# A change to a kernel

A Trainium2 kernel in raw Bass. Each change is traced through the code before it is run; then its result is given, and at the end why.

## The inputs

The reference program's inputs, by name, type and shape:

~~~text
x: float32 [3125, 128]
src: int32 [53125]
dst: int32 [53125]
edge_attr_32: float32 [53125, 32]
L0_gnn_W: float32 [128, 128]
L0_gnn_att: float32 [256]
L0_gnn_bias: float32 [128]
L1_gnn_Wq: float32 [128, 128]
L1_gnn_bq: float32 [128]
L1_gnn_Wk: float32 [128, 128]
L1_gnn_bk: float32 [128]
L1_gnn_Wv: float32 [128, 128]
L1_gnn_bv: float32 [128]
L1_gnn_We: float32 [32, 8]
L1_gnn_be: float32 [8]
L1_gnn_Wo: float32 [128, 128]
L1_gnn_bo: float32 [128]
L1_gnn_gamma: float32 [128]
L1_gnn_beta: float32 [128]
~~~

## The kernel

This version passes the check below. Parts that the changes do not touch are left out, as marked.

~~~python
from contextlib import ExitStack
import concourse.bass as bass
from concourse import mybir
F32 = mybir.dt.float32
BF16 = mybir.dt.bfloat16
I32 = mybir.dt.int32
ALU = mybir.AluOpType
ACT = mybir.ActivationFunctionType
AX = mybir.AxisListType
NODES, EDGES, F, ED, H = 3125, 53125, 128, 32, 8
DH = F // H
P = 128
BN = 125
BLOCKS = NODES // BN
TILES = -(-EDGES // P)
FULL = EDGES // P
REST = EDGES - FULL * P
GV = P // H
GROUPS = -(-(TILES + BLOCKS - 1) // GV)
VISITS = GROUPS * GV
# ... lines 21 to 25 left out
QV = 4
VP = 112
VK = VISITS // VP
GK = VP // GV
SLOT = DH + 2
W0 = F + H
W1 = 2 * F
ROW = 2 * P + 2
ATTR_C = 16
AG = -(-TILES // ATTR_C)
PAD_DST = 4000
BIG = float(2 ** 100)
LOW = -BIG
# ... lines 39 to 44 stand in the diff
def gnn_kernel(nc, x, src, dst, edge_attr, w0, att, bias0, wq, bq, wk, bk, wv, bv, we, be, wo, bo, gamma,
               beta, out):
    ctx = ExitStack()
    def sb(name, shape, dt=F32):
        return ctx.enter_context(nc.sbuf_tensor(name, shape, dt))
    def sem(name):
        return ctx.enter_context(nc.semaphore(name))
    def wait(eng, s, value):
        if not isinstance(value, int) or value > 0:
            if isinstance(s, Signal):
                eng.wait_ge(s.s, s.base + value)
            else:
                eng.wait_ge(s, value)
    with ctx:
        edge_rows = nc.dram_tensor("edge_rows", (TILES + 1, ROW), I32, kind="Internal").ap()
# ... lines 60 to 63 left out
        xs = sb("xs", [BN, BLOCKS, F])
        hn = sb("hn", [BN, BLOCKS, F])
        h0b = sb("h0b", [P, VISITS * H])
        h0 = h0b[0:BN, 0:BLOCKS * W0].rearrange("p (b f) -> p b f", f=W0)
        ebias = h0b[:, 0:VISITS * H].rearrange("p (v h) -> p v h", h=H)
        nd = sb("nd", [BN, BLOCKS, 2 * H])
        nd3 = sb("nd3", [BN, BLOCKS, 3, 2 * H], BF16)
        acc = sb("acc", [BN, BLOCKS, H * SLOT])
# ... lines 72 to 74 left out
        G = sb("G", [P, UNROLL, GV, W1])
# ... lines 76 to 79 left out
        work2 = G[0:BN, :, :, :].rearrange("p u v f -> p (u v f)")[:, BLOCKS * F:2 * BLOCKS * F].rearrange(
            "p (b f) -> p b f", f=F)
        bias_v = G[0:VP, :, :, :].rearrange("p u v f -> p (u v f)")[:, 8192:8192 + VK * P * H].rearrange(
            "p (k e h) -> p k e h", k=VK, h=H)
        rows_i = G[0:VP, :, :, :].rearrange("p u v f -> p (u v f)")[:, 0:VK * ROW].bitcast(I32).rearrange(
            "p (k r) -> p k r", k=VK)
        S = sb("S", [P, UNROLL, GV, BN])
        ST_ = sb("ST", [P, GV, P])
        ST = ST_[0:BN, :, :]
        ST_b = ST_[0:BN, :, :].rearrange("p v e -> p (v e)").bitcast(BF16)[:, 0:GV * P].rearrange("p (v e) -> p v e", v=GV)
        PV = sb("PV", [P, GV, H, SLOT])
# ... lines 91 to 95 left out
        def views(tensor, start, shapes):
            made, at = [], start
            for parts, shape, dt in shapes:
                size = 1
                for d in shape:
                    size *= d
                v = tensor[0:parts, at:at + size]
                if dt is not F32:
                    v = v.bitcast(dt)
                names = "abc"[:len(shape)]
                made.append(v.rearrange(f"p ({' '.join(names)}) -> p {' '.join(names)}", **dict(zip(names, shape)))
                            if len(shape) > 1 else v)
                at += size
# ... lines 109 to 117 stand in the diff
            (BN, (6, BLOCKS * H), F32), (VP, (VK, ROW), F32)))
        nst = nst_.rearrange("p k (b h) -> p k b h", h=H)
        pen = sb("pen", [P, GROUPS, P + 1], BF16)
        pcur = sb("pcur", [P, UNROLL, P + 1], BF16)
        idx_all = sb("idx_all", [P, VISITS + UNROLL * GV], I32)
        idx_stage = sb("idx_stage", [P, UNROLL, GV], I32)
# ... lines 124 to 144 left out
        attrT = sb("attrT", [P, QV * P])
        ident = sb("ident", [P, P])
        ones = sb("ones", [P, P])
# ... lines 148 to 156 stand in the diff
        Hsel = sb("Hsel", [P, H])
        E0 = sb("E0", [P, H])
        pad_i = sb("pad_i", [1, 2, P + 2], I32)
        FL = sb("FL", [TILES // QV, 2, QV])
        vstat = sb("vstat", [VP, 10, VK])
        tidx = sb("tidx", [VP, VK], I32)
        chain_b = sb("chain_b", [VP, 2, VK, H])
        w0n = sb("w0n", [F, F])
        attc = sb("attc", [P, 2])
        attblk = sb("attblk", [P, 2 * H])
        WA = sb("WA", [P, F + 2 * H])
        Wqkv = sb("Wqkv", [P, 3 * F])
        Wo = sb("Wo", [P, F])
        WeBD = sb("WeBD", [P, QV, H])
# ... lines 171 to 191 stand in the diff
        s_penfree = sem("pen_bank_free")
        s_idx0 = sem("first_indices")
        s_watt, s_wps, s_wc = sem("att_blocks"), sem("weights_products"), sem("weights_ready")
        s_tab = [sem("table0_out"), sem("table1_out")]
        s_ebout, s_ebin, s_ebt, s_ebe = sem("bias_rows_out"), sem("bias_rows_in"), sem("bias_transposed"), sem("bias_copied")
        s_ebfin = sem("bias_complete")
        s_out = sem("out_written")
        s_self, s_hp, s_kvb, s_hrelu, s_xbeta, s_norm, s_res = (sem(n) for n in (
# ... lines 200 to 206 stand in the diff
                         carry=GROUPS, u_done=GROUPS, hop2=GROUPS, cc_mul=GROUPS, cc_done=GROUPS, f_done=GROUPS,
                         m_done=GROUPS, dd_ready=2 * GROUPS, p_ready=GROUPS, ps_ready=GROUPS, pT=GROUPS, pcols=GROUPS,
                         pv_ready=QUARTERS, mm_done=SUMMED, acc_added=SUMMED, df=2 * GROUPS, r8_ready=GROUPS,
# ... lines 210 to 212 left out
        class Layer:
            def __init__(self, n):
                self.sem = {k: sem(f"{k}_{n}") for k in NODE_SEMS} | loop_sem
                self.base = {k: (n == 1) * v for k, v in LOOP_SEMS.items()}
            def __getitem__(self, k):
                return Signal(self.sem[k], self.base.get(k, 0))
        L = [Layer(0), Layer(1)]
# ... lines 220 to 223 left out
        NODE_SEMS = NODE_SEMS[:5]
# ... lines 225 to 245 left out
        def attr_done(q):
            return min(q + 1, AG) if isinstance(q, int) else q + 1
        def restages(g):
# ... lines 249 to 263 stand in the diff
                         dst[FULL * P - 1:EDGES].rearrange("(a c) -> a c", a=1)).then_inc(s_er, 16)
            sp.dma_start(edge_rows[0:1, P:P + 1], pad_i[0:1, 0, P:P + 1]).then_inc(s_er, 16)
            sp.dma_start(edge_rows[FULL:FULL + 1, REST:P], pad_i[0:1, 0, 0:P - REST]).then_inc(s_er, 16)
# ... lines 267 to 277 stand in the diff
                wait(sp, L[0]["feat_out"], n + 1)
                sp.dma_start(table0_v[:, b0:b0 + nb, :], h0[:, b0:b0 + nb, :]).then_inc(s_tab[0], 16)
            sp.wait_ge(s_tail, 32)
            sp.wait_ge(s_penfree, -(-GROUPS // 3))
            def step(g, u, i, new, mid, old):
                if not has_attr(g, new):
                    return
                wait(sp, a_T, g - UNROLL + 1)
                to = attr_in[:, u, :]
                for lo, hi in ((0, 112), (112, 127)):
                    sp.dma_start(to[lo:hi, :],
                                 bass.AP(tensor=edge_attr.tensor, offset=lo * TILES * ED + g * (ATTR_C * ED),
                                         ap=[[TILES * ED, hi - lo], [1, ATTR_C * ED]])).then_inc(s_attr[u], 16)
# ... lines 291 to 311 left out
        def _(pool):
            n = [0]
            Rep4 = Rep.rearrange("p r (v h) -> p r v h", h=H)
            def then(ins):
                n[0] += 1
                ins.then_inc(s_pool, 1)
                pool.wait_ge(s_pool, n[0])
            pool.memset(pad_i[0:1, 0, 0:P], 0).then_inc(s_pool, 1)
            pool.memset(pad_i[0:1, 0, P:P + 2], -1).then_inc(s_pool, 1)
            pool.memset(pad_i[0:1, 1, :], PAD_DST).then_inc(s_pool, 1)
            pool.memset(ones[:, :], 1.0).then_inc(s_pool, 1)
            n[0] = 4
            then(pool.memset(dst_nat, NODES - 1))
            pool.sem_inc(s_const, 1)
            pool.memset(ident[:, :], 0.0).then_inc(s_pool, 1)
            pool.memset(HselT[:, :, :], 0.0).then_inc(s_pool, 1)
            pool.memset(Rep, 0.0).then_inc(s_pool, 1)
            n[0] += 3
# ... lines 330 to 338 stand in the diff
                                    base=0, pattern=[[0, H]], channel_multiplier=1))
            pool.sem_inc(s_const, 1)
            then(pool.affine_select(out=HselT[:, :, :], in_=HselT[:, :, :], compare_op=ALU.not_equal, fill=1.0,
                                    base=0, pattern=[[0, GV], [-1, H]], channel_multiplier=1))
            then(pool.affine_select(out=Rep4, in_=Rep4, compare_op=ALU.not_equal, fill=1.0,
                                    base=0, pattern=[[-GV, GK], [-1, GV], [0, H]], channel_multiplier=1))
            for t, w, k in ((headmask, H, DH), (Vsel, GV, H)):
                then(pool.affine_select(out=t[:, :], in_=ones[:, 0:w], compare_op=ALU.is_ge, fill=0.0,
                                        base=0, pattern=[[-k, w]], channel_multiplier=1))
                then(pool.affine_select(out=t[:, :], in_=t[:, :], compare_op=ALU.is_ge, fill=0.0,
                                        base=k - 1, pattern=[[k, w]], channel_multiplier=-1))
            pool.sem_inc(s_const, 1)
            pool.wait_ge(s_er, 160)
            pool.wait_ge(s_tidx, 1)
# ... lines 353 to 358 stand in the diff
                    wait(pool, s["idx_staged"], g - (UNROLL - 1))
                    for j in range(new):
                        wait(pool, s["pv_ready"], 4 * (g - UNROLL) + j + 1)
                        pool.sem_inc(s_go, 1)
                        for v in range(QV * j, QV * j + QV):
                            pool.indirect_dma_start(
                                G[:, u, v, 0:w], None, table,
                                bass.IndirectOffsetOnAxis(ap=idx_stage[:, u, v:v + 1], axis=0)
# ... lines 367 to 383 left out
            for b0, nb in CHUNKS:
                wait(pool, L[1]["kv_copied"], b0 + nb)
                pool.tensor_tensor(kv[:, b0:b0 + nb, :], kv[:, b0:b0 + nb, :],
                                   rowv[:, 2:4, :].rearrange("p k f -> p (k f)").unsqueeze(1).to_broadcast([BN, nb, 2 * F]),
                                   ALU.add).then_inc(s_kvb, 1)
            pool.wait_ge(s_tab[1], 16 * len(CHUNKS))
            pool.wait_ge(s_ebt, VK * H)
# ... lines 391 to 393 left out
            for n, (b0, nb) in enumerate(CHUNKS):
                b = slice(b0, b0 + nb)
                pool.wait_ge(s_norm, n + 1)
# ... lines 397 to 414 stand in the diff
            act.wait_ge(s_vte, 2)
            act.activation(idx_stage[:, :, :].rearrange("p u v -> p (u v)"), idx_all[:, 0:UNROLL * GV], ACT.Copy).then_inc(s_idx0, 1)
            act.wait_ge(s_vt, 3)
            for k, w in enumerate((H * SLOT, F, 3 * 2 * H)):
                act.activation(offs[k], ex[0][0:1, 0:VISITS], ACT.Copy, scale=float(w)).then_inc(s_vte, 1)
            act.wait_ge(s_vt, 4)
            for k in range(2):
                to = chain_pen[:, k, :].rearrange("p (g v) -> p g v", v=GV)
                act.activation(to[:, :, ::-1] if k else to, bank[4 + k][0:H, 0:VISITS].rearrange("p (g v) -> p g v", v=GV),
                               ACT.Copy, scale=BIG).then_inc(s_vte, 1)
            act.wait_ge(s_vt, 5)
            act.activation(first_lid[:, :], sm[0:H, 256:256 + GROUPS], ACT.Copy).then_inc(s_vte, 1)
            def deviations(s, c, source, scrap):
                wait(act, s["xc"], c + 1)
                b0, nb = CHUNKS[c]
                for b in range(b0, b0 + nb):
                    last = act.activation(scrap[:, b, :], source[:, b, :], ACT.Square, bias=st[:, 1, b:b + 1],
                                          accum_out=st[:, 2, b:b + 1])
                last.then_inc(s.sem["sq"], 1)
            def root(s, c):
                wait(act, s["var"], c + 1)
                b0, nb = CHUNKS[c]
                act.activation(st[:, 4, b0:b0 + nb], st[:, 3, b0:b0 + nb], ACT.Sqrt).then_inc(s.sem["std"], 1)
            def transposed(s, n, used, count, rectify=True):
                wait(act, s["hT_ps"], n + 1)
# ... lines 440 to 465 stand in the diff
                wait(act, s_penfree, c - 1)
                act.activation(prod[:, c % 2, 0:ng * (P + 2)], ms[c % 2][:, 0:ng * (P + 2)], ACT.Copy,
                               scale=BIG).then_inc(s_pene, 1)
            def layer(n):
                s = L[n]
                pen_f = pen[:, :, :].rearrange("p g e -> p (g e)")
                def evac(g, j):
                    wait(act, s["t_done"], 4 * g + j + 1)
                    wait(act, s["expanded"], 4 * (g - 1) + j + 1)
                    act.activation((ST if n else ST_b)[:, QV * j:QV * j + QV, :],
                                   tp[j % 2][0:BN, :].rearrange("p (v e) -> p v e", v=QV), ACT.Copy).then_inc(s.sem["st_ready"], 1)
# ... lines 477 to 540 left out
                        act.activation(kv[:, b, :], feat_bank(b)[0:BN, F:3 * F], ACT.Copy).then_inc(L[1].sem["kv_copied"], 1)
# ... lines 542 to 546 left out
            def msgs_transposed(n):
# ... lines 548 to 550 left out
                act.activation(HT[:, n % 2, 0:nb * BN], tp[n % 2][:, 0:nb * BN], ACT.Copy).then_inc(s_fTe, 1)
            msgs_transposed(0)
            msgs_transposed(1)
            for k in range(len(CHUNKS) + 1):
                if k + 2 < len(CHUNKS):
                    msgs_transposed(k + 2)
                if k < len(CHUNKS):
                    deviations(F_, k, hn, work3)
                if k:
                    root(F_, k - 1)
        @block.tensor
# ... lines 562 to 578 stand in the diff
                last = pe.transpose(tp[0][:, VP * k:VP * k + VP], rows_f[:, k, 0:P], iv)
            last.then_inc(s_vt, 1)
            pe.wait_ge(s_vlid, 1)
            for k in range(VK):
                last = pe.transpose(tp[1][:, VP * k:VP * k + VP], lid_v[:, k, :], iv)
            last.then_inc(s_vt, 1)
            for k in range(VK):
                last = pe.matmul(ex[0][0:1, VP * k:VP * k + VP], vstat[:, 5, k:k + 1], iv, start=True, stop=True)
            last.then_inc(s_vt, 1)
            for m in range(2):
                for k in range(VK):
                    last = pe.matmul(bank[4 + m][0:H, VP * k:VP * k + VP],
                                     chain_b[:, m, k, :], iv, start=True, stop=True)
# ... lines 592 to 614 stand in the diff
                wait(pe, s_pene, c - 1)
                for g in range(3 * c, min(3 * c + 3, GROUPS)):
                    last = pe.matmul(ms[c % 2][:, (g % 3) * (P + 2):(g % 3 + 1) * (P + 2)],
                                     Rep[:, g % GK, :], rows_f[:, g // GK, P:ROW],
                                     start=True, stop=True)
                last.then_inc(s_pent, 1)
            def layer(n):
# ... lines 622 to 624 left out
                def one_hot_T(g, u, j):
                    wait(pe, s["S_ready"], 4 * g + j + 1)
                    wait(pe, s["st_ready"], 4 * g + j - 1)
                    for k in range(QV):
                        last = pe.transpose(tp[j % 2][0:BN, k * P:k * P + P], S[:, u, QV * j + k, :], ident[:, :])
# ... lines 630 to 657 left out
                def step(g, u, i, new, mid, old):
# ... lines 659 to 717 left out
                    if n == 0 and has_attr(g, new):
                        pe.wait_ge(s_attr[u], 48 * (i + 1))
                        wait(pe, a_Te, g)
                        for k in range(QV):
                            last = pe.transpose(ex[1][:, k * P:k * P + P], attr_in[:, u, k * P:k * P + P], ident[:, :])
                        last.then_inc(a_T, 1)
                    if mid:
# ... lines 725 to 728 left out
                        pe.transpose(sT[:, 2 * P:3 * P], EP[:, 0, :], ident[:, :]).then_inc(s.sem["pT"], 1)
                        wait(pe, s["r8_ready"], q + 1)
                        wait(pe, s["ohf_ready"], q + 1)
                        pe.matmul(sm[0:BN, 128:128 + H], OHF[:, :], R8[:, :], start=True, stop=True).then_inc(s.sem["al_mm"], 1)
                    if 2 * old > 7:
                        sums(g, u, 7)
                    if n == 0 and has_attr(g, new):
                        wait(pe, a_Te, g + 1)
                        wait(pe, a_out, g)
                        wait(pe, s["al_ready"], g)
                        for k in range(QV):
                            last = pe.matmul(sm[:, 256 + 32 * k:256 + 32 * k + 32], attrT[:, k * P:k * P + P],
# ... lines 741 to 747 stand in the diff
            for n, (b0, nb) in enumerate(CHUNKS):
                transposes(L[1], n, b0, nb)
                wait(pe, L[1]["hT"], n + 1)
                for k in range(nb):
                    wait(pe, L[1]["feat_out"], m - FEAT_BANKS + 1)
                    pe.matmul(feat_bank(m)[0:BN, 0:3 * F], HT[:, n % 2, k * BN:k * BN + BN], Wqkv[:, :],
                              start=True, stop=True).then_inc(L[1].sem["feat_done"], 1)
                    m += 1
            wait(pe, L[1]["feat_out"], BLOCKS)
            pe.wait_ge(s_ebin, 16 * VK)
# ... lines 758 to 762 left out
            for n, (b0, nb) in enumerate(CHUNKS):
                pe.wait_ge(s_fin_on, n + 1)
                wait(pe, s_fTe, n - 1)
                for k in range(nb):
                    last = pe.transpose(tp[n % 2][:, k * BN:k * BN + BN], work2[:, b0 + k, :], ident[0:BN, 0:BN])
                last.then_inc(s_fT, 1)
                pe.wait_ge(s_fTe, n + 1)
                wait(pe, s_fh, n - 1)
                for k in range(nb):
                    last = pe.matmul(ex[n % 2][0:BN, k * F:k * F + F], HT[:, n % 2, k * BN:k * BN + BN], Wo[:, :],
                                     start=True, stop=True)
                last.then_inc(s_fo, 1)
        @block.vector
        def _(ve):
            n_v = [0]
            def then(ins):
                n_v[0] += 1
# ... lines 780 to 829 stand in the diff
                ve.tensor_scalar(st[:, 1, b], st[:, 0, b], -1.0 / F, None, op0=ALU.mult).then_inc(s.sem["xc"], 1)
            def variance(s, c):
                b = slice(CHUNKS[c][0], sum(CHUNKS[c]))
                wait(ve, s["sq"], c + 1)
                ve.tensor_scalar(st[:, 3, b], st[:, 2, b], 1.0 / F, 1e-5, op0=ALU.mult, op1=ALU.add).then_inc(s.sem["var"], 1)
            def normalise(s, c, source, to):
                b0, nb = CHUNKS[c]
                wait(ve, s["std"], c + 1)
                then(ve.reciprocal(st[:, 5, b0:b0 + nb], st[:, 4, b0:b0 + nb]))
                for b in range(b0, b0 + nb):
# ... lines 840 to 872 stand in the diff
            ve.scalar_tensor_tensor(nd[:, :, H:2 * H], nst[:, 0, :, :], SLOPE, nst[:, 0, :, :], op0=ALU.mult,
                                    op1=ALU.max).then_inc(s_v, 1)
            n_v[0] += 1
            ve.wait_ge(s_v, n_v[0])
            then(ve.tensor_copy(nd3[:, :, 0, :], nd[:, :, :]))
            then(ve.tensor_tensor(nd[:, :, :], nd[:, :, :], nd3[:, :, 0, :], ALU.subtract))
# ... lines 879 to 884 stand in the diff
                d = prod[:, c % 2, 0:ng * (P + 2)].rearrange("p (g e) -> p g e", g=ng)
                ve.tensor_tensor(pen[:, 3 * c:3 * c + ng, :], d[:, :, 0:P + 1], d[:, :, 1:P + 2], ALU.subtract).then_inc(s_penfree, 1)
            ve.wait_ge(s_penfree, -(-GROUPS // 3))
            ve.wait_ge(s_vte, 8)
            ve.wait_ge(s_bz, 16)
            then(ve.tensor_tensor(xs[:, :, :], xs[:, :, :], rowv[:, 0, :].unsqueeze(1).to_broadcast([BN, BLOCKS, F]), ALU.add))
            def layer(n):
                s = L[n]
                k = 2 - n
                acc_f = acc[:, :, :].rearrange("p b f -> p (b f)")
# ... lines 895 to 1157 left out
                        ve.tensor_tensor(q_sb[:, b, :], feat_bank(b)[0:BN, 0:F], rowv[:, 1, :], ALU.add).then_inc(L[1].sem["feat_out"], 1)
# ... lines 1159 to 1193 left out
_OUTS = [((3125, 128), 'float32')]
# ... lines 1195 to 1210 left out
    got = tuple(r.results[0][f"out_{i}_dram"] for i in range(len(_OUTS)))
    return got[0]
~~~

## The check

Each version is built for the chip and then run in the instruction-level simulator with its race detector on. The run must end, and the outputs must be finite and agree with the reference within bounds. A version can fail by a data race, a semaphore race, a deadlock, NaN or inf, wrong values, a read of memory that it has not written, or a refusal by the build. The simulator fills memory that was never written with NaN and refuses most reads of bytes that still belong to an earlier tile.

## Change 1, to the kernel above

~~~diff
--- before.py
+++ after.py
@@ -39,6 +39,9 @@
 SLOPE = 0.2
 CHUNKS = [(s, min(3, BLOCKS - s)) for s in range(0, BLOCKS, 3)]
 FEAT_BANKS = 4
+FAR = 10000.0
+ROWS_AT = 6
+X_PARTS = [(0, 1), (1, 3), (3, 6), (6, len(CHUNKS))]
 class Signal:
     def __init__(self, s, base):
         self.s, self.base = s, base
@@ -109,9 +112,9 @@
             return made
         S_flat = S[:, :, :, :].rearrange("p k v n -> p (k v n)")
         work3 = S_flat[0:BN, 0:BLOCKS * F].rearrange("p (b f) -> p b f", f=F)
-        dst_nat, ge, vend, vtmp, lid_v, FLB_, cmpb, iota_i = views(S_flat, 0, (
-            (TILES // QV, (QV * P,), I32), (BLOCKS - 1, (2, TILES), F32), (VP, (TILES,), F32), (VP, (2, TILES), F32),
-            (VP, (VK, P), F32), (TILES // QV, (2 * QV, BLOCKS - 1), F32), (VP, (VK, BLOCKS - 1), F32), (P, (P,), I32)))
+        dst_nat, before_, below, cuts, lid_v, cmpb, iota_i = views(S_flat, 0, (
+            (TILES // QV, (QV * P,), I32), (TILES // QV, (2 * (BLOCKS - 1), QV), F32), (TILES // QV, (2, BLOCKS - 1), F32),
+            (VP, (7, BLOCKS - 1), F32), (VP, (VK, P), F32), (VP, (3 * VK, BLOCKS - 1), F32), (P, (P,), I32)))
         HT, Rep = views(ST_[:, :, :].rearrange("p v e -> p (v e)"), 0, (
             (P, (2, 3 * BN), F32), (VP, (GK, GV * H), F32)))
         nst_, rows_f = views(PV[:, :, :, :].rearrange("p v h k -> p (v h k)"), 0, (
@@ -148,9 +151,8 @@
         iota_n = sb("iota_n", [P, P])
         thr_row = sb("thr_row", [P, BLOCKS - 1])
         thr_i = sb("thr_i", [P, BLOCKS - 1], I32)
-        thr_col = sb("thr_col", [P, 1])
         vcol = sb("vcol", [VP, VK])
-        vcol_i = sb("vcol_i", [VP, VK + 1], I32)
+        vcol_i = sb("vcol_i", [VP, VK], I32)
         headmask = sb("headmask", [P, H])
         Vsel = sb("Vsel", [P, GV])
         HselT = sb("HselT", [H, GV, H])
@@ -171,21 +173,25 @@
         rowv = sb("rowv", [BN, 7, F])
         be_r = sb("be_r", [P, H])
         st = sb("st", [BN, 6, BLOCKS])
+        halves = sb("halves", [BN, BLOCKS, 6])
+        mv = sb("mv", [BN, BLOCKS, 2])
+        eps = sb("eps", [BN, 2])
         bank = [ctx.enter_context(nc.psum_tensor(f"bank{i}", [P, 512], F32)) for i in range(8)]
         tp = bank[0:2]
         ex = bank[2:4]
         ms = bank[4:6]
         sT = bank[6]
         sm = bank[7]
-        s_dst, s_x, s_w, s_pad, s_er, s_bz = (sem(n) for n in (
-            "dst_in", "x_in", "weights_in", "pads_out", "edge_rows_out", "bias_pad_out"))
+        s_dst, s_w0, s_w, s_er, s_bz, s_acc0, s_eps = (sem(n) for n in (
+            "dst_in", "first_weights_in", "weights_in", "edge_rows_out", "bias_pad_out", "sums_cleared", "eps_set"))
+        s_x = [sem(f"x_in{k}") for k in range(len(X_PARTS))]
         s_tail = sem("attr_tail_out")
         s_attr = [sem(f"attr_in{k}") for k in range(UNROLL)]
         s_rows = sem("rows_in")
         s_const = sem("constants")
         s_pool = sem("pool_done")
         s_v = sem("vector_done")
-        s_fl, s_flT, s_ge, s_diff = sem("firsts_lasts"), sem("firsts_lasts_rows"), sem("block_steps"), sem("steps_summed")
+        s_fl, s_cuts = sem("tiles_below"), sem("tiles_below_summed")
         s_tidx, s_rowsf, s_vlid = sem("tile_index"), sem("rows_as_float"), sem("visit_ids")
         s_vt, s_vte = sem("visit_transposes"), sem("visit_copies")
         s_pent, s_pene = sem("pen_spread"), sem("pen_copied")
@@ -200,7 +206,8 @@
             "loop_sums", "loop_messages", "keys_values_complete", "h_rectified", "x_plus_beta",
             "normalised", "result"))
         s_go = sem("quarters_gathered")
-        NODE_SEMS = ("xc", "sq", "var", "std", "hn", "hT_ps", "hT", "feat", "feat_out", "feat_done", "kv_copied")
+        NODE_SEMS = ("xc", "sq", "var", "std", "hn", "hT_ps", "hT", "feat", "feat_out", "feat_done", "kv_copied",
+                     "halves", "inverse", "scales")
         LOOP_SEMS = dict(S_ready=QUARTERS, t_done=QUARTERS, st_ready=QUARTERS, expanded=QUARTERS, qk_done=0,
                          score_parts=GROUPS, scores_ready=GROUPS, es_ready=GROUPS, scoreT=GROUPS, esT_ready=GROUPS,
                          smax_ready=GROUPS, edge_scans=2 * GROUPS, rh_ready=GROUPS, hop1=GROUPS, x_done=GROUPS,
@@ -249,15 +256,20 @@
             return not (isinstance(g, int) and g + UNROLL >= GROUPS)
         @block.sync
         def _(sp):
+            x_v = x.rearrange("(b p) f -> p b f", p=BN)
+            def load_x(k):
+                b0, b1 = CHUNKS[X_PARTS[k][0]][0], sum(CHUNKS[X_PARTS[k][1] - 1])
+                sp.dma_start(xs[:, b0:b1, :], x_v[:, b0:b1, :]).then_inc(s_x[k], 16)
+            load_x(0)
+            load_x(1)
             sp.wait_ge(s_const, 1)
             a = 96 * QV * P
             sp.dma_start(dst_nat[0:96, :], dst[0:a].rearrange("(p c) -> p c", p=96)).then_inc(s_dst, 16)
             b = 103 * QV * P
             sp.dma_start(dst_nat[96:103, :], dst[a:b].rearrange("(p c) -> p c", c=QV * P)).then_inc(s_dst, 16)
             sp.dma_start(dst_nat[103:104, 0:EDGES - b], dst[b:EDGES].rearrange("(a c) -> a c", a=1)).then_inc(s_dst, 16)
-            sp.dma_start(edge_rows[0:FULL, 0:P], src[0:FULL * P].rearrange("(t c) -> t c", c=P)).then_inc(s_er, 16)
-            sp.dma_start(edge_rows[1:FULL, P:ROW],
-                         bass.AP(tensor=dst.tensor, offset=P - 1, ap=[[P, FULL - 1], [1, P + 2]])).then_inc(s_er, 16)
+            load_x(2)
+            load_x(3)
             sp.dma_start(edge_rows[0:1, P + 1:ROW], dst[0:P + 1].rearrange("(a c) -> a c", a=1)).then_inc(s_er, 16)
             sp.dma_start(edge_rows[FULL:FULL + 1, 0:REST], src[FULL * P:EDGES].rearrange("(a c) -> a c", a=1)).then_inc(s_er, 16)
             sp.dma_start(edge_rows[FULL:FULL + 1, P:P + 1 + REST],
@@ -267,11 +279,19 @@
             sp.dma_start(edge_rows[FULL + 1:FULL + 2, 0:P], pad_i[0:1, 0, 0:P]).then_inc(s_er, 16)
             sp.dma_start(edge_rows[FULL:FULL + 1, P + 1 + REST:ROW], pad_i[0:1, 1, 0:P + 1 - REST]).then_inc(s_er, 16)
             sp.dma_start(edge_rows[FULL + 1:FULL + 2, P:ROW], pad_i[0:1, 1, :]).then_inc(s_er, 16)
-            sp.dma_start(xs[:, :, :], x.rearrange("(b p) f -> p b f", p=BN)).then_inc(s_x, 16)
+            for k, w in enumerate((wq, wk, wv)):
+                sp.dma_start(Wqkv[:, F * k:F * k + F], w).then_inc(s_w, 16)
+            sp.dma_start(Wo[:, :], wo).then_inc(s_w, 16)
+            sp.wait_ge(s_v, 1)
+            for c in range(QV):
+                sp.dma_start(WeBD[ED * c:ED * c + ED, c, :], we).then_inc(s_w, 16)
+            for k, b in enumerate((bias0, bq, bk, bv, bo, gamma, beta)):
+                sp.dma_start(rowv[:, k, :], b.rearrange("(a f) -> a f", a=1).to_broadcast([BN, F])).then_inc(s_w, 16)
+            sp.dma_start(be_r[:, :], be.rearrange("(a f) -> a f", a=1).to_broadcast([P, H])).then_inc(s_w, 16)
             m = EDGES - 127 * TILES
             sp.dma_start(attr_tail[0:m, :], edge_attr[127 * TILES:EDGES, :]).then_inc(s_tail, 16)
             sp.dma_start(attr_tail[m:AG * ATTR_C, :], ones[0:AG * ATTR_C - m, 0:ED]).then_inc(s_tail, 16)
-            sp.wait_ge(s_v, 5)
+            sp.wait_ge(s_acc0, 1)
             sp.dma_start(bias_rows[TILES:TILES + 1, :], acc[0:1, :, :].rearrange("p b f -> p (b f)")[:, 0:P * H]).then_inc(s_bz, 16)
             table0_v = table0.rearrange("(b p) f -> p b f", p=BN)
             for n, (b0, nb) in enumerate(CHUNKS):
@@ -330,9 +350,8 @@
             then(pool.memset(E0[:, :], 0.0))
             pool.iota(iota_i[:, :], pattern=[[1, P]], base=0, channel_multiplier=0).then_inc(s_pool, 1)
             pool.iota(thr_i[:, :], pattern=[[BN, BLOCKS - 1]], base=BN, channel_multiplier=0).then_inc(s_pool, 1)
-            pool.iota(vcol_i[:, 0:VK], pattern=[[VP, VK]], base=0, channel_multiplier=1).then_inc(s_pool, 1)
-            pool.iota(vcol_i[:, VK:VK + 1], pattern=[[0, 1]], base=BN, channel_multiplier=BN).then_inc(s_pool, 1)
-            n[0] += 4
+            pool.iota(vcol_i[:, :], pattern=[[VP, VK]], base=0, channel_multiplier=1).then_inc(s_pool, 1)
+            n[0] += 3
             then(pool.affine_select(out=ident[:, :], in_=ident[:, :], compare_op=ALU.not_equal, fill=1.0,
                                     base=0, pattern=[[-1, P]], channel_multiplier=1))
             then(pool.affine_select(out=E0[:, :], in_=E0[:, :], compare_op=ALU.not_equal, fill=1.0,
@@ -353,6 +372,7 @@
             for k in range(VK):
                 pool.indirect_dma_start(rows_i[:, k, :], None, edge_rows,
                                         bass.IndirectOffsetOnAxis(ap=tidx[:, k:k + 1], axis=0)).then_inc(s_rows, 16)
+            pool.memset(acc[:, :, :], 0.0).then_inc(s_acc0, 1)
             def gathers(n, table, w):
                 s = L[n]
                 def step(g, u, i, new, mid, old):
@@ -397,18 +417,40 @@
                 pool.tensor_tensor(work[:, b, :], work[:, b, :], xs[:, b, :], ALU.add).then_inc(s_res, 1)
         @block.scalar
         def _(act):
-            act.dma_start(w0n[:, :], w0).then_inc(s_w, 16)
+            act.dma_start(w0n[:, :], w0).then_inc(s_w0, 16)
             for k in range(2):
-                act.dma_start(attc[:, k:k + 1], att.rearrange("(t p a) -> t p a", p=P, a=1)[k]).then_inc(s_w, 16)
-            for k, w in enumerate((wq, wk, wv)):
-                act.dma_start(Wqkv[:, F * k:F * k + F], w).then_inc(s_w, 16)
-            act.dma_start(Wo[:, :], wo).then_inc(s_w, 16)
-            act.wait_ge(s_v, 5)
-            for c in range(QV):
-                act.dma_start(WeBD[ED * c:ED * c + ED, c, :], we).then_inc(s_w, 16)
-            for k, b in enumerate((bias0, bq, bk, bv, bo, gamma, beta)):
-                act.dma_start(rowv[:, k, :], b.rearrange("(a f) -> a f", a=1).to_broadcast([BN, F])).then_inc(s_w, 16)
-            act.dma_start(be_r[:, :], be.rearrange("(a f) -> a f", a=1).to_broadcast([P, H])).then_inc(s_w, 16)
+                act.dma_start(attc[:, k:k + 1], att.rearrange("(t p a) -> t p a", p=P, a=1)[k]).then_inc(s_w0, 16)
+            act.dma_start(edge_rows[0:FULL, 0:P], src[0:FULL * P].rearrange("(t c) -> t c", c=P)).then_inc(s_er, 16)
+            act.dma_start(edge_rows[1:FULL, P:ROW],
+                          bass.AP(tensor=dst.tensor, offset=P - 1, ap=[[P, FULL - 1], [1, P + 2]])).then_inc(s_er, 16)
+            act.wait_ge(s_eps, 1)
+            act.activation(eps[:, 1:2], eps[:, 0:1], ACT.Sqrt)
+            act.wait_ge(s_wps, 2)
+            act.activation(WA[:, 0:F], sm[:, 0:F], ACT.Copy).then_inc(s_wc, 1)
+            act.activation(WA[:, F:F + 2 * H], sm[:, F:F + 2 * H], ACT.Copy).then_inc(s_wc, 1)
+            def spread(c):
+                wait(act, L[0]["xc"], c + 1)
+                b0, nb = CHUNKS[c]
+                act.activation(st[:, 4, b0:b0 + nb], mv[:, b0:b0 + nb, 1], ACT.Sqrt, bias=eps[:, 0:1]).then_inc(L[0].sem["std"], 1)
+            def rectified(c):
+                wait(act, L[0]["scales"], c + 1)
+                b0, nb = CHUNKS[c]
+                for b in range(b0, b0 + nb):
+                    last = act.activation(hn[:, b, :], xs[:, b, :], ACT.Relu, bias=st[:, 1, b:b + 1], scale=st[:, 5, b:b + 1])
+                last.then_inc(L[0].sem["hn"], 1)
+            def features0(n):
+                b0, nb = CHUNKS[n]
+                wait(act, L[0]["feat"], n + 1)
+                got = ex[n % 2][0:BN, 0:nb * (F + 2 * H)].rearrange("p (b f) -> p b f", b=nb)
+                act.activation(h0[:, b0:b0 + nb, :], got[:, :, 0:W0], ACT.Copy).then_inc(L[0].sem["feat_out"], 1)
+                act.activation(nd[:, b0:b0 + nb, 0:H], got[:, :, W0:W0 + H], ACT.Copy).then_inc(L[0].sem["feat_done"], 1)
+            for k in range(len(CHUNKS) + 3):
+                if k < len(CHUNKS):
+                    spread(k)
+                if 0 <= k - 1 < len(CHUNKS):
+                    rectified(k - 1)
+                if 0 <= k - 3:
+                    features0(k - 3)
             act.wait_ge(s_vt, 2)
             act.activation(idx_all[:, 0:VISITS], tp[0][:, 0:VISITS], ACT.Copy).then_inc(s_vte, 1)
             act.activation(lid[:, :], tp[1][:, 0:VISITS], ACT.Copy).then_inc(s_vte, 1)
@@ -440,26 +482,6 @@
                 wait(act, used, count)
                 nb = CHUNKS[n][1]
                 act.activation(HT[:, n % 2, 0:nb * BN], tp[n % 2][:, 0:nb * BN], ACT.Relu if rectify else ACT.Copy).then_inc(s.sem["hT"], 1)
-            def features0(n):
-                b0, nb = CHUNKS[n]
-                if n == 0:
-                    wait(act, s_wc, 2)
-                wait(act, L[0]["feat"], n + 1)
-                got = ex[n % 2][0:BN, 0:nb * (F + 2 * H)].rearrange("p (b f) -> p b f", b=nb)
-                act.activation(h0[:, b0:b0 + nb, :], got[:, :, 0:W0], ACT.Copy).then_inc(L[0].sem["feat_out"], 1)
-                act.activation(nd[:, b0:b0 + nb, 0:H], got[:, :, W0:W0 + H], ACT.Copy).then_inc(L[0].sem["feat_done"], 1)
-            act.wait_ge(s_wps, 2)
-            act.activation(WA[:, 0:F], sm[:, 0:F], ACT.Copy).then_inc(s_wc, 1)
-            act.activation(WA[:, F:F + 2 * H], sm[:, F:F + 2 * H], ACT.Copy).then_inc(s_wc, 1)
-            for k in range(len(CHUNKS) + 3):
-                if k < len(CHUNKS):
-                    deviations(L[0], k, xs, work2)
-                if 0 <= k - 1 < len(CHUNKS):
-                    root(L[0], k - 1)
-                if 0 <= k - 2 < len(CHUNKS):
-                    transposed(L[0], k - 2, L[0]["feat"], k - 3)
-                if 0 <= k - 3:
-                    features0(k - 3)
             for c in range(-(-GROUPS // 3)):
                 ng = min(3, GROUPS - 3 * c)
                 act.wait_ge(s_pent, c + 1)
@@ -562,17 +584,34 @@
         def _(pe):
             regs = [pe.alloc_register(f"pe_off{k}") for k in range(GV)]
             t4 = TILES // QV
-            pe.wait_ge(s_const, 2)
             pe.wait_ge(s_fl, 1)
-            for w in range(2):
-                for k in range(QV):
-                    last = pe.matmul(bank[w][0:BLOCKS - 1, k:TILES:QV], FLB_[:, w * QV + k, :], ident[0:t4, 0:t4], start=True, stop=True)
-            last.then_inc(s_flT, 1)
-            pe.wait_ge(s_ge, 1)
-            pe.matmul(bank[2][0:VP, 0:TILES], ones[0:BLOCKS - 1, 0:VP], ge[:, 1, :], start=True, stop=True).then_inc(s_diff, 1)
+            pe.matmul(bank[2][0:VP, 0:2 * (BLOCKS - 1)], ones[0:t4, 0:VP], below[:, :, :].rearrange("p w b -> p (w b)"),
+                      start=True, stop=True).then_inc(s_cuts, 1)
             pe.wait_ge(s_watt, 1)
             pe.transpose(sm[:, 0:F], w0n[:, :], ident[:, :]).then_inc(s_wps, 1)
             pe.matmul(sm[:, F:F + 2 * H], w0n[:, :], attblk[:, :], start=True, stop=True).then_inc(s_wps, 1)
+            def transposes(s, n, b0, nb):
+                wait(pe, s["hn"], n + 1)
+                wait(pe, s["hT"], n - 1)
+                for k in range(nb):
+                    last = pe.transpose(tp[n % 2][:, k * BN:k * BN + BN], hn[:, b0 + k, :], ident[0:BN, 0:BN])
+                last.then_inc(s.sem["hT_ps"], 1)
+            wait(pe, s_wc, 2)
+            def features(n):
+                wait(pe, L[0]["hT"], n + 1)
+                wait(pe, L[0]["feat_out"], n - 1)
+                wait(pe, L[0]["feat_done"], n - 1)
+                for k in range(CHUNKS[n][1]):
+                    last = pe.matmul(ex[n % 2][0:BN, k * (F + 2 * H):(k + 1) * (F + 2 * H)], HT[:, n % 2, k * BN:k * BN + BN],
+                                     WA[:, :], start=True, stop=True)
+                last.then_inc(L[0].sem["feat"], 1)
+            for n, (b0, nb) in enumerate(CHUNKS):
+                transposes(L[0], n, b0, nb)
+                if n:
+                    features(n - 1)
+            features(len(CHUNKS) - 1)
+            wait(pe, L[0]["feat_done"], len(CHUNKS))
+            wait(pe, L[0]["hT"], len(CHUNKS))
             pe.wait_ge(s_rowsf, 1)
             iv = ident[0:VP, 0:VP]
             for k in range(VK):
@@ -592,23 +631,6 @@
             last.then_inc(s_vt, 1)
             pe.wait_ge(s_vte, 2)
             pe.matmul(sm[0:H, 256:256 + GROUPS], E0[:, :], lid[:, 0:VISITS:GV], start=True, stop=True).then_inc(s_vt, 1)
-            def transposes(s, n, b0, nb):
-                wait(pe, s["hn"], n + 1)
-                wait(pe, s["hT"], n - 1)
-                for k in range(nb):
-                    last = pe.transpose(tp[n % 2][:, k * BN:k * BN + BN], hn[:, b0 + k, :], ident[0:BN, 0:BN])
-                last.then_inc(s.sem["hT_ps"], 1)
-            pe.wait_ge(s_vte, 5)
-            wait(pe, s_wc, 2)
-            for n, (b0, nb) in enumerate(CHUNKS):
-                transposes(L[0], n, b0, nb)
-                wait(pe, L[0]["hT"], n + 1)
-                wait(pe, L[0]["feat_out"], n - 1)
-                wait(pe, L[0]["feat_done"], n - 1)
-                for k in range(nb):
-                    last = pe.matmul(ex[n % 2][0:BN, k * (F + 2 * H):(k + 1) * (F + 2 * H)], HT[:, n % 2, k * BN:k * BN + BN],
-                                     WA[:, :], start=True, stop=True)
-                last.then_inc(L[0].sem["feat"], 1)
             pe.wait_ge(s_const, 3)
             pe.wait_ge(s_vte, 7)
             for c in range(-(-GROUPS // 3)):
@@ -741,7 +763,7 @@
                                              WeBD[:, :, :].rearrange("p c h -> p (c h)"), start=True, stop=True)
                         last.then_inc(a_mm, 1)
                 run_groups(pe, step)
-            pe.wait_ge(s_w, 19 * 16)
+            pe.wait_ge(s_w, 16 * 16)
             wait(pe, L[0]["feat_done"], len(CHUNKS) + 1)
             layer(0)
             m = 0
@@ -780,50 +802,117 @@
                 ins.then_inc(s_v, 1)
                 ve.wait_ge(s_v, n_v[0])
             regs = [ve.alloc_register(f"ve_off{k}") for k in range(GV)]
-            then(ve.memset(WeBD[:, :, :], 0.0))
+            ve.memset(WeBD[:, :, :], 0.0).then_inc(s_v, 1)
             ve.memset(idx_all[:, VISITS:], 0).then_inc(s_v, 1)
             ve.memset(D[:, :, :, :], LOW).then_inc(s_v, 1)
-            ve.memset(PV[:, :, :, :], 0.0).then_inc(s_v, 1)
             n_v[0] += 3
-            then(ve.memset(acc[:, :, :], 0.0))
+            ve.memset(eps[:, :], 1e-5).then_inc(s_eps, 1)
+            nb_ = BLOCKS - 1
+            t4 = TILES // QV
             ve.wait_ge(s_const, 2)
-            ve.tensor_copy(iota_n[:, :], iota_i[:, :]).then_inc(s_v, 1)
             ve.tensor_copy(thr_row[:, :], thr_i[:, :]).then_inc(s_v, 1)
-            ve.tensor_copy(vcol[:, :], vcol_i[:, 0:VK]).then_inc(s_v, 1)
-            n_v[0] += 3
-            then(ve.tensor_copy(thr_col[0:BLOCKS - 1, :], vcol_i[0:BLOCKS - 1, VK:VK + 1]))
+            n_v[0] += 1
+            then(ve.tensor_copy(vcol[:, :], vcol_i[:, :]))
             ve.wait_ge(s_dst, 48)
             then(ve.tensor_copy(FL[:, :, :], dst_nat[:, :].rearrange("p (k c) -> p c k", k=QV)[:, ::P - 1, :]))
-            t4 = TILES // QV
-            ve.tensor_copy(FLB_,
-                           FL[:, :, :].rearrange("p w k -> p (w k)").unsqueeze(2).to_broadcast([t4, 2 * QV, BLOCKS - 1])
-                           ).then_inc(s_fl, 1)
-            ve.wait_ge(s_flT, 1)
-            then(ve.tensor_scalar(ge[:, 0, :], bank[1][0:BLOCKS - 1, 0:TILES], thr_col[0:BLOCKS - 1, :], None, op0=ALU.is_ge))
-            ve.scalar_tensor_tensor(ge[:, 1, :], bank[0][0:BLOCKS - 1, 0:TILES], thr_col[0:BLOCKS - 1, :], ge[:, 0, :],
-                                    op0=ALU.is_lt, op1=ALU.mult).then_inc(s_ge, 1)
-            ve.memset(vtmp[:, 0, :], 1.0).then_inc(s_v, 1)
+            then(ve.tensor_tensor(before_.rearrange("p (w b) k -> p w b k", w=2),
+                                  FL[:, :, :].unsqueeze(2).to_broadcast([t4, 2, nb_, QV]),
+                                  thr_row[0:t4, :].unsqueeze(1).unsqueeze(3).to_broadcast([t4, 2, nb_, QV]), ALU.is_lt))
+            ve.tensor_reduce(below.rearrange("p w b -> p (w b)"), before_, AX.X, ALU.add).then_inc(s_fl, 1)
+            ve.tensor_scalar(vstat[:, 0, :], vcol[:, :], FAR, None, op0=ALU.subtract).then_inc(s_v, 1)
+            ve.memset(cuts[:, 6, :], 0.0).then_inc(s_v, 1)
+            ve.tensor_copy(iota_n[:, :], iota_i[:, :]).then_inc(s_v, 1)
+            n_v[0] += 3
+            ve.wait_ge(s_v, n_v[0])
+            first_in, last_in, inside, rank, visit, tile = (cuts[:, k, :] for k in range(6))
+            ve.wait_ge(s_cuts, 1)
+            then(ve.tensor_copy(cuts[:, 0:2, :].rearrange("p w b -> p (w b)"), bank[2][0:VP, 0:2 * nb_]))
+            then(ve.tensor_tensor(inside, first_in, last_in, ALU.subtract))
+            then(ve.tensor_tensor_scan(rank, cuts[:, 6, :], inside, 0.0, ALU.add, ALU.add))
+            ve.scalar_tensor_tensor(tile, inside, -FAR, last_in, op0=ALU.mult, op1=ALU.add).then_inc(s_v, 1)
             n_v[0] += 1
-            ve.wait_ge(s_v, n_v[0])
-            ve.wait_ge(s_diff, 1)
-            then(ve.tensor_tensor_scan(vend[:, :], vtmp[:, 0, :], bank[2][0:VP, 0:TILES], 0.0, ALU.add, ALU.add))
-            for k in range(VK):
-                then(ve.scalar_tensor_tensor(vtmp[:, 1, :], vend[:, :], vcol[:, k:k + 1], vend[:, :], op0=ALU.is_le, op1=ALU.mult))
-                ve.tensor_reduce(vstat[:, 1, k:k + 1], vtmp[:, 1, :], AX.X, ALU.max).then_inc(s_v, 1)
-                n_v[0] += 1
-                then(ve.tensor_scalar(vtmp[:, 0, :], vend[:, :], vcol[:, k:k + 1], None, op0=ALU.is_le))
-                then(ve.tensor_reduce(vstat[:, 0, k:k + 1], vtmp[:, 0, :], AX.X, ALU.add))
-            ve.tensor_copy(tidx[:, :], vstat[:, 0, :]).then_inc(s_tidx, 1)
-            ve.wait_ge(s_w, 19 * 16)
+            then(ve.tensor_tensor(visit, tile, rank, ALU.add))
+            def visits_by_cut(to, limit, cut, op):
+                then(ve.tensor_tensor(cmpb[:, VK * to:VK * to + VK, :], cut.unsqueeze(1).to_broadcast([VP, VK, nb_]),
+                                      limit.unsqueeze(2).to_broadcast([VP, VK, nb_]), op))
+            visits_by_cut(0, vstat[:, 0, :], visit, ALU.is_le)
+            then(ve.tensor_reduce(vstat[:, 1, :], cmpb[:, 0:VK, :], AX.X, ALU.add))
+            then(ve.tensor_tensor(vstat[:, 2, :], vcol[:, :], vstat[:, 1, :], ALU.subtract))
+            ve.tensor_scalar(tidx[:, :], vstat[:, 2, :], float(TILES), None, op0=ALU.min).then_inc(s_tidx, 1)
+            ve.wait_ge(s_w0, 48)
             ve.wait_ge(s_const, 3)
             for k in range(2):
                 ve.tensor_scalar(attblk[:, k * H:k * H + H], headmask[:, :], attc[:, k:k + 1], None, op0=ALU.mult).then_inc(s_v, 1)
             n_v[0] += 2
             ve.wait_ge(s_v, n_v[0])
             ve.sem_inc(s_watt, 1)
-            then(ve.tensor_reduce(Hsel[:, :], ident[:, :].rearrange("p (v h) -> p h v", h=H), AX.X, ALU.add))
-            then(ve.tensor_scalar(Wqkv[:, 0:F], Wqkv[:, 0:F], DH ** -0.5, None, op0=ALU.mult))
-            then(ve.tensor_scalar(rowv[:, 1, :], rowv[:, 1, :], DH ** -0.5, None, op0=ALU.mult))
+            def halves_of(c):
+                for k, (c0, c1) in enumerate(X_PARTS):
+                    if c == c0:
+                        ve.wait_ge(s_x[k], 16)
+                b0, nb = CHUNKS[c]
+                for b in range(b0, b0 + nb):
+                    last = ve.bn_stats(halves[:, b, :], xs[:, b, :])
+                last.then_inc(L[0].sem["halves"], 1)
+            def moments(c):
+                wait(ve, L[0]["halves"], c + 1)
+                b0, nb = CHUNKS[c]
+                for b in range(b0, b0 + nb):
+                    last = ve.bn_aggr(mv[:, b, :], halves[:, b, :])
+                last.then_inc(L[0].sem["xc"], 1)
+            def inverses(c):
+                wait(ve, L[0]["std"], c + 1)
+                b0, nb = CHUNKS[c]
+                ve.reciprocal(st[:, 5, b0:b0 + nb], st[:, 4, b0:b0 + nb]).then_inc(L[0].sem["inverse"], 1)
+            def shifts(c):
+                wait(ve, L[0]["inverse"], c + 1)
+                b0, nb = CHUNKS[c]
+                ve.scalar_tensor_tensor(st[:, 1, b0:b0 + nb], mv[:, b0:b0 + nb, 0], -1.0, st[:, 5, b0:b0 + nb],
+                                        op0=ALU.mult, op1=ALU.mult).then_inc(L[0].sem["scales"], 1)
+            def transposed0(n):
+                wait(ve, L[0]["hT_ps"], n + 1)
+                wait(ve, L[0]["feat"], n - 1)
+                nb = CHUNKS[n][1]
+                ve.tensor_copy(HT[:, n % 2, 0:nb * BN], tp[n % 2][:, 0:nb * BN]).then_inc(L[0].sem["hT"], 1)
+            def visit_blocks():
+                then(ve.tensor_scalar(vstat[:, 3, :], vstat[:, 2, :], float(TILES), None, op0=ALU.min))
+                then(ve.tensor_scalar(vstat[:, 4, :], vstat[:, 3, :], FAR, None, op0=ALU.subtract))
+                visits_by_cut(1, vstat[:, 3, :], first_in, ALU.is_le)
+                visits_by_cut(2, vstat[:, 4, :], tile, ALU.is_lt)
+                ve.tensor_reduce(vstat[:, 5, :], cmpb[:, VK:2 * VK, :], AX.X, ALU.add).then_inc(s_v, 1)
+                ve.tensor_reduce(vstat[:, 6, :], cmpb[:, 2 * VK:3 * VK, :], AX.X, ALU.add).then_inc(s_v, 1)
+                n_v[0] += 2
+                then(ve.tensor_tensor(vstat[:, 1, :], vstat[:, 1, :], vstat[:, 5, :], ALU.add))
+                then(ve.tensor_tensor(vstat[:, 1, :], vstat[:, 1, :], vstat[:, 6, :], ALU.subtract))
+                then(ve.tensor_scalar(vstat[:, 5, :], vstat[:, 1, :], float(BLOCKS - 1), None, op0=ALU.min))
+                then(ve.tensor_scalar(vstat[:, 6, :], vstat[:, 5, :], float(BN), None, op0=ALU.mult))
+            def visit_rows():
+                ve.wait_ge(s_rows, 16 * VK)
+                ve.tensor_copy(rows_f[:, :, :], rows_i[:, :, :]).then_inc(s_rowsf, 1)
+                ve.wait_ge(s_rowsf, 1)
+                ve.tensor_tensor(vstat[:, 7, :], rows_f[:, :, P], rows_f[:, :, 2 * P], ALU.subtract).then_inc(s_v, 1)
+                ve.tensor_tensor(vstat[:, 8, :], rows_f[:, :, P + 1], rows_f[:, :, 2 * P + 1], ALU.subtract).then_inc(s_v, 1)
+                n_v[0] += 2
+                then(ve.tensor_tensor(lid_v[:, :, :], rows_f[:, :, P + 1:2 * P + 1],
+                                      vstat[:, 6, :].unsqueeze(2).to_broadcast([VP, VK, P]), ALU.subtract))
+                then(ve.tensor_copy(chain_b[:, :, :, :].rearrange("p m k h -> p (m k) h"),
+                                    vstat[:, 7:9, :].rearrange("p m k -> p (m k)").unsqueeze(2).to_broadcast([VP, 2 * VK, H])))
+                ve.sem_inc(s_vlid, 1)
+            for k in range(len(CHUNKS) + 2):
+                if k < len(CHUNKS):
+                    halves_of(k)
+                if 0 <= k - 1 < len(CHUNKS):
+                    inverses(k - 1)
+                if k < len(CHUNKS):
+                    moments(k)
+                if 0 <= k - 1 < len(CHUNKS):
+                    shifts(k - 1)
+                if 0 <= k - 2:
+                    transposed0(k - 2)
+                if k == 2:
+                    visit_blocks()
+                if k == ROWS_AT:
+                    visit_rows()
             def sums_of(s, c, source):
                 b = slice(CHUNKS[c][0], sum(CHUNKS[c]))
                 then(ve.tensor_reduce(st[:, 0, b], source[:, b, :], AX.X, ALU.add))
@@ -840,33 +929,6 @@
                     last = ve.tensor_scalar(to[:, b, :], source[:, b, :], st[:, 1, b:b + 1], st[:, 5, b:b + 1],
                                             op0=ALU.add, op1=ALU.mult)
                 last.then_inc(s.sem["hn"], 1)
-            ve.wait_ge(s_rows, 16 * VK)
-            ve.tensor_copy(rows_f[:, :, :], rows_i[:, :, :]).then_inc(s_rowsf, 1)
-            ve.wait_ge(s_rowsf, 1)
-            then(ve.tensor_tensor(cmpb[:, :, :], rows_f[:, :, P + 1:P + 2].to_broadcast([VP, VK, BLOCKS - 1]),
-                                  thr_row[0:VP, :].unsqueeze(1).to_broadcast([VP, VK, BLOCKS - 1]), ALU.is_ge))
-            then(ve.tensor_reduce(vstat[:, 2, :], cmpb[:, :, :], AX.X, ALU.add))
-            then(ve.tensor_tensor(vstat[:, 3, :], vcol[:, :], vstat[:, 1, :], ALU.subtract))
-            then(ve.tensor_tensor(vstat[:, 4, :], vstat[:, 3, :], vstat[:, 2, :], ALU.add))
-            then(ve.tensor_scalar(vstat[:, 5, :], vstat[:, 4, :], float(BLOCKS - 1), None, op0=ALU.min))
-            then(ve.tensor_scalar(vstat[:, 6, :], vstat[:, 5, :], float(BN), None, op0=ALU.mult))
-            then(ve.tensor_tensor(vstat[:, 7, :], rows_f[:, :, P], rows_f[:, :, 2 * P], ALU.subtract))
-            then(ve.tensor_tensor(vstat[:, 8, :], rows_f[:, :, P + 1], rows_f[:, :, 2 * P + 1], ALU.subtract))
-            ve.tensor_copy(chain_b[:, :, :, :].rearrange("p m k h -> p (m k) h"),
-                           vstat[:, 7:9, :].rearrange("p m k -> p (m k)").unsqueeze(2).to_broadcast([VP, 2 * VK, H])
-                           ).then_inc(s_v, 1)
-            n_v[0] += 1
-            then(ve.tensor_tensor(lid_v[:, :, :], rows_f[:, :, P + 1:2 * P + 1],
-                                  vstat[:, 6, :].unsqueeze(2).to_broadcast([VP, VK, P]), ALU.subtract))
-            ve.sem_inc(s_vlid, 1)
-            ve.wait_ge(s_x, 16)
-            for k in range(len(CHUNKS) + 2):
-                if k < len(CHUNKS):
-                    sums_of(L[0], k, xs)
-                if 0 <= k - 1 < len(CHUNKS):
-                    variance(L[0], k - 1)
-                if 0 <= k - 2:
-                    normalise(L[0], k - 2, xs, hn)
             wait(ve, L[0]["feat_out"], len(CHUNKS))
             wait(ve, L[0]["feat_done"], len(CHUNKS))
             then(ve.tensor_tensor(nst[:, 0, :, :], h0[:, :, F:W0], nd[:, :, 0:H], ALU.add))
@@ -879,6 +941,11 @@
             then(ve.tensor_copy(nd3[:, :, 1, :], nd[:, :, :]))
             then(ve.tensor_tensor(nd[:, :, :], nd[:, :, :], nd3[:, :, 1, :], ALU.subtract))
             ve.tensor_copy(nd3[:, :, 2, :], nd[:, :, :]).then_inc(L[0].sem["feat_done"], 1)
+            ve.wait_ge(s_w, 16 * 16)
+            ve.tensor_reduce(Hsel[:, :], ident[:, :].rearrange("p (v h) -> p h v", h=H), AX.X, ALU.add).then_inc(s_v, 1)
+            ve.tensor_scalar(Wqkv[:, 0:F], Wqkv[:, 0:F], DH ** -0.5, None, op0=ALU.mult).then_inc(s_v, 1)
+            n_v[0] += 2
+            then(ve.tensor_scalar(rowv[:, 1, :], rowv[:, 1, :], DH ** -0.5, None, op0=ALU.mult))
             for c in range(-(-GROUPS // 3)):
                 ng = min(3, GROUPS - 3 * c)
                 ve.wait_ge(s_pene, c + 1)
~~~

### Trace

1. Hunks in order.
 - Constants FAR, ROWS_AT, X_PARTS.
 - S views: dst_nat, before_, below, cuts, lid_v, cmpb, iota_i. thr_col goes; vcol_i shrinks to VK.
 - New SBUF halves, mv, eps. New semaphores s_w0, s_acc0, s_eps, s_x list, s_cuts; three more NODE_SEMS.
 - Sync: x in four parts; weights move here; wait s_acc0 before the bias pad row.
 - Pool: one iota fewer; acc memset after the row gathers.
 - Scalar: two edge_rows DMAs, eps Sqrt, WA copies, then spread/rectified/features0.
 - Tensor: one matmul into bank[2]; layer 0 transposes and features come before the visit transposes; s_w becomes 16 * 16.
 - Vector: PV and acc memsets go; new cut arithmetic, bn_stats pipeline, visit_blocks, visit_rows; Hsel, Wqkv and rowv scaling move later.

2. Sizes. TILES = 416, BLOCKS = 25, GROUPS = 28, VISITS = 448, VK = 4. The S views take 512 + 192 + 48 + 168 + 512 + 288 + 128 = 1848 words. S holds UNROLL * 2000 words, so they fit. The new tensors add 600 + 200 + 8 bytes per partition, a small growth.

3. DMA counts. s_w: 3 + 1 + 4 + 7 + 1 = 16 transfers, matching 16 * 16. s_w0: w0 and two att columns make 48. s_er: eight on sync plus two on scalar make 160. s_x parts cover blocks 0:3, 3:9, 9:18, 18:25, with halves_of waiting at chunks 0, 1, 3, 6. All agree.

4. Does the WeBD DMA start before its memset ends? `sp.wait_ge(s_v, 1)` follows the first increment of s_v, which sits on the WeBD memset. VectorE's queue is strict FIFO by the Trainium skill's PSUM page, so the first increment is that one. Closed.

5. acc. Pool's memset increments s_acc0; sync waits for it, stores the row with s_bz, and vector waits `s_bz, 16` before layer(0). Closed. The removed PV memset leaves 72 of 2304 columns unwritten by nst_ and rows_f; the loop's PV writes are in left-out lines, so this stays undecided.

6. Tensor start. The removed `s_const, 2` wait is covered: s_fl is raised after vector passed s_const 2, and s_watt after s_const 3. The matmul has K = 104, M = 112, N = 48 in bank[2]. Vector copies it out before transposed0(0), and features(0) waits for hT 1, so bank[2] is not overwritten early.

7. Pipeline deadlock? At vector trip k = 2: inverses(1) needs std 2, from spread(1) on scalar trip 1; that needs xc 2, from moments(1). transposed0(0) needs hT_ps 1, from hn 1, from scales 1 = shifts(0) on trip 1. Middle, k = 6: transposed0(4) needs hn 5 = rectified(4) on scalar trip 5, which needs xc 6 and scales 5, both raised by vector trip 5. visit_rows waits for s_rows 64, which needs only s_er and s_tidx. Last, k = 10: transposed0(8) needs feat 7 = features(6), issued before transposes(8). Scalar's features0(8) needs feat 9. No cycle.

8. Bank reuse. transposes(n) waits hT n - 1, covering the copy of n - 2; features(n) waits feat_out and feat_done n - 1. Before tp[0] and ex[0] serve the visit rows, tensor waits feat_done 9 and hT 9. The removed `s_vte, 5` wait is no longer needed for ex[0], since features now come first.

9. Cut arithmetic. A = first_in, B = last_in, inside = A - B, 0 or 1. A crossed boundary has visit = B - 10000 + rank, so `visit <= v - 10000` counts duplicate visits up to v; an uncrossed one is non-negative and fails it. Tile = v - duplicates, clamped to 416. Block = duplicates + count(A <= tile) - count(crossed and B < tile), capped at 24. The values are right provided each operand is complete.

10. Vector read-after-write in the cuts. `then` issues its instruction and waits afterwards; it waits for nothing beforehand. Rank: `then(ve.tensor_tensor_scan(rank, ...))`, complete. Next:
 `ve.scalar_tensor_tensor(tile, inside, -FAR, last_in, ...).then_inc(s_v, 1)`
 `n_v[0] += 1`
 The old `ve.wait_ge(s_v, n_v[0])` after this line is deleted by the hunk, and next comes `then(ve.tensor_tensor(visit, tile, rank, ALU.add))`. With s_v counts: 3 memsets, thr_row 4, vcol 5, FL 6, before_ 7, vstat0/cuts6/iota_n 10 with a wait, cuts copy 11, inside 12, rank 13, tile 14. The visit instruction issues after a wait of 13 only. It reads cuts[:, 5, :] while the write of 14 may be unfinished. Is that ordered by the engine itself? The Trainium skill's VectorE page says the DRAIN does not make a same-engine read-after-write safe with no semaphore between two consecutive DVE ops, and reports a stale tail. Nothing closes this.

11. The same shape in visit_blocks: the reduces into vstat[:, 5, :] and vstat[:, 6, :] increment s_v, `n_v[0] += 2` follows, and `then(ve.tensor_tensor(vstat[:, 1, :], vstat[:, 1, :], vstat[:, 5, :], ALU.add))` issues with no wait. One instruction lies between writer and reader, which in the measurement hid staleness, but no semaphore orders the pair. The vstat6 read comes after a full wait.

12. Contrast: attblk uses `n_v[0] += 2` followed by `ve.wait_ge(s_v, n_v[0])`, and the nd step keeps that wait too. In visit_rows the instruction after `n_v[0] += 2` reads only rows_f and vstat6, so it is clean, and chain_b follows its wait. halves to mv, std to inverse and inverse to shift all have semaphores.

13. Hsel now follows the feat_done increment that tensor waits on. Its tensor reader is in left-out lines, so it is undecided.

14. Forecast. Counts, cycle and arithmetic hold. The unordered pair on cuts[:, 5, :] is present on every schedule, is met early, and comes before any consequence in values; the vstat[:, 5, :] pair follows it. A data race report is expected first.

Verdict before the run: it fails with a data race (chance of passing: 7 in 100).

### Result

The version failed with a data race.

~~~text
RaceCondition: Single-core race (core 0)
READ(S) without proper synchronization with prior op WRITE(S) which is DVE instruction #16, but this READ is only synchronized with DVE instructions through #15.
Prior Instruction I-9448 : DVE TensorScalarPtr wait:S[vector_done]>=13 out=[dt.float32@S_set+872:[[6000, 112], [1, 24]]] in=[dt.float32@S_set+800:[[6000, 112], [1, 24]], -10000, dt.float32@S_set+776:[[6000, 112], [1, 24]]] op0=AluOpType.mult reverse0=False op1=AluOpType.add reverse1=False apply_transpose=False is_tensor_scalar_addr=False is_scalar_tensor_tensor=True is_tensor_tensor_scan=False negate_second_output=False  update:S[vector_done]++1
Current Instruction I-9449 : DVE TensorTensor out=[dt.float32@S_set+848:[[6000, 112], [1, 24]]] in=[dt.float32@S_set+872:[[6000, 112], [1, 24]], dt.float32@S_set+824:[[6000, 112], [1, 24]]] op=AluOpType.add  update:S[vector_done]++1
~~~

## Trying a fix

Steps 10 and 11 found this. Instruction 16 in the message is the write of `tile` (`S_set+872`), which waits for 13. Instruction I-9449 reads it into `visit` (`S_set+848`) with no wait for 14. The `vstat[:, 5, :]` pair in `visit_blocks` has the same slip, so each reader needs a wait for `n_v[0]`.

~~~diff
--- before.py
+++ after.py
@@ -832,4 +832,5 @@
             ve.scalar_tensor_tensor(tile, inside, -FAR, last_in, op0=ALU.mult, op1=ALU.add).then_inc(s_v, 1)
             n_v[0] += 1
+            ve.wait_ge(s_v, n_v[0])
             then(ve.tensor_tensor(visit, tile, rank, ALU.add))
             def visits_by_cut(to, limit, cut, op):
@@ -883,4 +884,5 @@
                 ve.tensor_reduce(vstat[:, 6, :], cmpb[:, 2 * VK:3 * VK, :], AX.X, ALU.add).then_inc(s_v, 1)
                 n_v[0] += 2
+                ve.wait_ge(s_v, n_v[0])
                 then(ve.tensor_tensor(vstat[:, 1, :], vstat[:, 1, :], vstat[:, 5, :], ALU.add))
                 then(ve.tensor_tensor(vstat[:, 1, :], vstat[:, 1, :], vstat[:, 6, :], ALU.subtract))
~~~

The first wait asks for 14, which the write of `tile` supplies; the second asks for a count that both reduces have already been issued to reach. No increment is added, so later counts stand and no new cycle arises. What remains open is whether the left-out loop needs the removed `PV` memset or reads `Hsel` before its later write is ordered. Both are likely fine, and a pass is more likely than not. Chance of passing: 76 in 100.

The patched version passed the check.

The message reports the `tile` pair, and with both waits in place the simulator's check passes; the patched version was not run on a chip. The patch cures the fault: each new wait asks for exactly the count already issued, adds no increment, and gives up only the issue of each reader before its writer has finished. No run tested the hunk in `visit_blocks` alone, so its need is not proven by a run. The forecast's "likely fine" on `PV` and `Hsel` guessed at left-out lines. The printed lines show no other place to mend.

## Why change 1 failed

The rule that decides the case is on the Trainium skill's VectorE page: program order alone does not make a VectorE read safe when it directly follows the VectorE write, and a wait on the writer's semaphore removes the hazard. `then` waits only after its own instruction, so it protects later readers and not its own inputs.

The `tile` and `visit` lines are new. Before the change, the results that the tile arithmetic read next came from `then`, as in `then(ve.tensor_tensor_scan(vend[:, :], ...))`, or had a later wait ahead of their reader.

A chip may be harmed: the page reports stale reads on trn2 between two consecutive VectorE operations without a semaphore. This exact pair was not run there. A stale `tile` would corrupt `visit`, and through it `tidx`.

The trace in hindsight. The forecast was right. Step 10 decided it, with the correct counts 13 and 14 and the correct buffer.

Step 5's "72 of 2304 columns unwritten" counts the extent of the two views, and only for partitions 0 to 111 (1200 + 1032 = 2232). Partitions 112 to 124 have 1104 columns outside the views, and 125 to 127 all 2304. Of `nst_`, the printed lines write only the first 200 of its 1200 columns; any other writes are in left-out lines.

The pair in step 11 has one VectorE instruction between writer and reader, which in the page's measurement on trn2 removed the staleness, so harm on a chip is less well supported there than for `tile`. The `PV` doubt in step 5 and the `Hsel` doubt in step 13 rested on left-out lines; the passing run settles them for the simulator only.

To carry over. When VectorE setup code is rewritten with bare `.then_inc(s_v, 1)` and `n_v[0] += ...`, check for each such write that a wait reaching its count stands before the first instruction that reads it, because a helper that waits after its own instruction does not protect that instruction's inputs.
